# A change to a kernel

A Trainium2 kernel in raw Bass. Each change is traced through the code before it is run; then its result is given, and at the end why.

## The inputs

From the reference program:

~~~python
kernel_name = 'mk_hybrid_d1_jaxref_r8_f1d7cb'
~~~

The reference program's inputs, by name, type and shape:

~~~text
L0_attn_a_hidden_states: float32 [1, 2048, 256]
L0_attn_a_Wq: float32 [256, 384]
L0_attn_a_Wk: float32 [256, 384]
L0_attn_a_Wv: float32 [256, 384]
L0_attn_a_Wa: float32 [256, 6]
L0_attn_a_Wb: float32 [256, 6]
L0_attn_a_Wg: float32 [256, 384]
L0_attn_a_Wo: float32 [384, 256]
L0_attn_a_conv_q: float32 [384, 4]
L0_attn_a_conv_k: float32 [384, 4]
L0_attn_a_conv_v: float32 [384, 4]
L0_attn_a_rms_w: float32 [64]
L0_attn_b_Wq: float32 [256, 256]
L0_attn_b_Wkv: float32 [256, 64]
L0_attn_b_Wk: float32 [64, 256]
L0_attn_b_Wv: float32 [64, 256]
L0_attn_b_Wo: float32 [256, 256]
L0_ffn_gate_up_proj: float32 [8, 352, 256]
L0_ffn_down_proj: float32 [8, 256, 176]
L0_ffn_router_w: float32 [8, 256]
~~~

## The kernel

This version passes the check below. Parts that the changes do not touch are left out, as marked.

~~~python
from contextlib import ExitStack
import numpy as np
import concourse.bass as bass
from concourse import mybir
P = 128
F32 = mybir.dt.float32
F32R = mybir.dt.float32r
BF16 = mybir.dt.bfloat16
I32 = mybir.dt.int32
ALU = mybir.AluOpType
ACT = mybir.ActivationFunctionType
AX = mybir.AxisListType
T, D = 2048, 256
KD = D // P
CH = 512
# ... lines 16 to 21 left out
VT, GT = 4, 3
NE, FH = 8, 176
FT = NE * FH // P
HB, HD = 16, 16
LAT = 64
PERSIST = 16
WIN = PERSIST + 2 * P
HG = HB // 2
STK = 3 * HD
# ... lines 31 to 33 left out
def now(it, k=1, n=1):
    return (it + 1) * n + k
def before(it, k=1, n=1):
    return it * n + k
def build(nc, t, out, stop=4):
    ctx = ExitStack()
    with ctx:
        def sb(name, shape, dt=F32):
            return ctx.enter_context(nc.sbuf_tensor(name, shape, dt))
# ... lines 43 to 59 left out
        def xcols(it, t0=0, n=TPC):
# ... lines 61 to 117 left out
        def tail_act(act, tl, it):
            act.wait_ge(tl.xT_ready, now(it + tl.turn0))
            act.activation(xTh[:, :, bass.ds(it * CH + tl.base, CH)], psY[:], ACT.Copy).then_inc(tl.xh_ready, 1)
# ... lines 121 to 126 left out
        with nc.Block() as block:
            @block.sync
            def _(sp):
                sp.dma_start(ident[:], t["ident"]).then_inc(consts_in, 16)
                for c in range(NCH):
                    tiles = slice(c * TPC, (c + 1) * TPC)
                    sp.dma_start(x[:].rearrange("p (t d) -> p t d", d=D)[:, tiles],
                                 t["x"].rearrange("(t p) d -> p t d", p=P)[:, tiles]).then_inc(x_chunk[c], 16)
                rec_load(sp)
# ... lines 136 to 191 left out
def recurrence_weights(nc, ctx, prep, t, sem):
    def sb(name, shape, dt=F32):
        return ctx.enter_context(nc.sbuf_tensor(name, shape, dt))
# ... lines 195 to 229 left out
    def load(sp):
        for dst, src in loads:
            sp.dma_start(dst, src).then_inc(a_in, 16)
    def split_dve(dve):
        n = 0
        def link(ins):
            nonlocal n
            n += 1
            ins.then_inc(prep_dve, 1)
# ... lines 239 to 254 left out
    def split_pool(pool):
        n = 0
        def link(ins):
            nonlocal n
            n += 1
            ins.then_inc(prep_pool, 1)
# ... lines 261 to 270 left out
def recurrence(nc, octx, ctx, wts, x, xTh, xTl, yT, psY, bank, tl, stand, credit, tail_norm_dve, tail_split_dve,
               tail_pool, tail_pe, tail_act, osem, ident, minus_half):
    wfh, wfl, wvh, wvl, wgh, wgl, woh, wol, wabh, wabl, sel, selr, headsum, convv, rmsw, sscale = wts
    with ctx:
        def sb(name, shape, dt=F32):
            return ctx.enter_context(nc.sbuf_tensor(name, shape, dt))
# ... lines 277 to 328 left out
        with nc.Block() as block:
            @block.tensor
            def _(pe):
# ... lines 332 to 353 left out
                def value_or_gate(it, i):
# ... lines 355 to 357 left out
                    if i < VT:
                        mm = project(it, psV[:, i % 2], wvh, wvl, i * P, (i + 1) * P)
                    else:
                        mm = project(it, psV[:, i % 2], wgh, wgl, (i - VT) * P, (i - VT + 1) * P)
                    mm.then_inc(vg_ready, 1)
# ... lines 363 to 420 left out
            def _(act):
                credit(act, (sg_ready, 1), (vg_out, NVG), (abs_ready, 1), (cos_ready, 1), (sin_ready, 1),
                       (sq_ready, GT), (tl.xh_ready, 1))
                def start(it):
# ... lines 425 to 428 left out
                    for i in range(2):
                        act.wait_ge(vg_ready, now(it, i + 1, NVG))
                        act.activation(vraw[:, i, PAD:PAD + CH], psV[:, i % 2], ACT.Copy).then_inc(vg_out, 1)
                def chunk(it, ahead):
                    for i in range(2, VT):
                        act.wait_ge(vg_ready, now(it, i + 1, NVG))
                        act.activation(vraw[:, i, PAD:PAD + CH], psV[:, i % 2], ACT.Copy).then_inc(vg_out, 1)
# ... lines 436 to 550 left out
def ffn_weights(nc, octx, t, sem):
    def sb(name, shape, dt=F32R):
        return octx.enter_context(nc.sbuf_tensor(name, shape, dt))
# ... lines 554 to 560 left out
    half = gu // 2
    with nc.sbuf_tensor("gu_raw", [P, KD, gu], F32) as gu_raw, \
         nc.sbuf_tensor("r_raw", [P, KD, NE], F32) as r_raw, nc.sbuf_tensor("s_raw", [NE, FT, P], F32) as s_raw:
        with nc.Block() as block:
            @block.sync
            def _(sp):
                for k in range(KD):
                    sp.dma_start(gu_raw[:, k], t["wgu"][k * P:(k + 1) * P]).then_inc(f_in if k == 0 else f_in1, 16)
                sp.dma_start(r_raw[:], t["wr"].rearrange("(k p) m -> p k m", p=P)).then_inc(f_small, 16)
                sp.dma_start(s_raw[:], t["selcw"]).then_inc(f_small, 16)
                sp.dma_start(lower[:], t["lower"].broadcast_to([P, NE * NE])).then_inc(f_small, 16)
            @block.scalar
            def _(act):
                act.wait_ge(f_in1, 16)
                act.activation(wguh[:, 1, half:], gu_raw[:, 1, half:], ACT.Copy).then_inc(f_act, 1)
                act.activation(wguh[:, 1, :half], gu_raw[:, 1, :half], ACT.Copy).then_inc(f_act, 1)
            @block.vector
            def _(dve):
# ... lines 579 to 588 left out
                dve.tensor_tensor(wgul[:, 1, :half], gu_raw[:, 1, :half], wguh[:, 1, :half].bitcast(F32), ALU.subtract)
            @block.gpsimd
            def _(pool):
                pool.wait_ge(f_act, 1)
                pool.tensor_tensor(wgul[:, 1, half:], gu_raw[:, 1, half:], wguh[:, 1, half:].bitcast(F32), ALU.subtract)
    return wguh, wgul, wrh, wrl, selcw, lower
def experts(nc, t, wts, x, xTh, xTl, yT, psY, bank, tl, stand, credit, tail_norm_dve, tail_split_dve,
# ... lines 596 to 603 left out
    with ctx:
        def sb(name, shape, dt=F32):
            return ctx.enter_context(nc.sbuf_tensor(name + ph, shape, dt))
# ... lines 607 to 643 left out
        with nc.Block() as block:
            @block.tensor
            def _(pe):
# ... lines 647 to 649 left out
                def project(it, dst, wh, wl, c0, c1):
                    n = 0
                    for k in range(KD):
                        for wt, xx in ((wh, xTh), (wl, xTh), (wh, xTl)):
                            mm = pe.matmul(dst, wt[:, k, c0:c1], xx[:, k, bass.ds(it * CH, CH)],
                                           start=n == 0, stop=n == 3 * KD - 1)
                            n += 1
                    return mm
# ... lines 658 to 663 left out
                def head(it, tail_of=None):
# ... lines 665 to 671 left out
                    for j in range(TPC):
                        mm = pe.transpose(psB[:, 1, j * NE:(j + 1) * NE], lg[:, j * P:(j + 1) * P],
                                          ident[0:NE, 0:NE])
                    mm.then_inc(lgT_ready, 1)
# ... lines 676 to 679 left out
                    for j in range(TPC):
                        mm = pe.transpose(psB[0:NE, 1, j * P:(j + 1) * P], cw[:, j], ident[:])
                    mm.then_inc(cwT_ready, 1)
                def down(it, i):
# ... lines 684 to 688 left out
                    for j in range(TPC):
                        for n, (h, w) in enumerate(((hh, wdh), (hl, wdh), (hh, wdl))):
                            mm = pe.matmul(yT[:, j * D:(j + 1) * D], h[:, i % 2, j * P:(j + 1) * P], w[:, i],
                                           start=i == 0 and n == 0 and j % 2 == 0,
                                           stop=i == FT - 1 and n == 2, skip_group_check=True)
                    mm.then_inc(down_done, 1)
# ... lines 695 to 716 left out
            def _(act):
# ... lines 718 to 724 left out
                def head(it, tail_of=None):
# ... lines 726 to 728 left out
                    act.activation(lg[:], psB[0:NE, 0], ACT.Copy).then_inc(lg_out, 1)
# ... lines 730 to 735 left out
                def tiles(it):
                    r = it + turns
                    for i in range(FT):
                        act.wait_ge(hid_done, now(r, i + 1, FT))
                        act.wait_ge(down_done, now(r, i - 1, FT))
                        act.activation(hh[:, i % 2], hid[:, i % 2], ACT.Copy).then_inc(hh_done, 1)
# ... lines 742 to 751 left out
            def _(sp):
                sp.dma_start(wd_raw[:], t["wd"].rearrange("(k p) m -> p k m", p=P)).then_inc(wd_in, 16)
                if last:
                    for c in range(NCH):
                        rows = slice(c * TPC, (c + 1) * TPC)
                        sp.wait_ge(tl.xl_ready, now(c + tl.turn0))
                        sp.dma_start(out.rearrange("(t p) d -> p t d", p=P)[:, rows],
                                     xcols(c).rearrange("p (t d) -> p t d", d=D)).then_inc(stored, 16)
                    sp.wait_ge(stored, 16 * NCH)
# ... lines 761 to 770 left out
            def _(dve):
# ... lines 772 to 780 left out
                def routing(it, split_of=None):
                    r = it + turns
                    n = 0
                    def step(ins):
                        nonlocal n
                        n += 1
                        ins.then_inc(route, 1)
# ... lines 788 to 853 left out
    g = lambda n: np.asarray(a["L0_attn_a_" + n])
    sel = np.zeros((2 * HA, 4, P), np.float32)
    selr = np.zeros((8, 2, P), np.float32)
    headsum = np.zeros((P, 2, 8), np.float32)
    for u in range(UNITS):
        for p, h in enumerate(heads_of_tile(u)):
            sel[h, u, p] = 1.0
            sel[HA + h, 2 + u, p] = 1.0
            selr[h, u, p] = 1.0
            headsum[p, u, h] = 1.0 / HV
    sscale = np.empty((P, 2), np.float32)
    sscale[:64, 0], sscale[64:, 0] = -TWO_PI, TWO_PI
    sscale[:, 1] = np.pi / 2
    return {
        "x": g("hidden_states").reshape(T, D),
        "ident": np.eye(P, dtype=np.float32),
        "wq": g("Wq")[:, cols_f], "wk": g("Wk")[:, cols_f],
        "cq": g("conv_q")[cols_f].T, "ck": g("conv_k")[cols_f].T, "freq": freq,
        "wv": g("Wv")[:, cols_v], "wg": g("Wg")[:, cols_g], "wo": g("Wo")[cols_g],
        "wab": np.concatenate([g("Wa"), g("Wb")], 1),
        "sel": sel, "selr": selr, "headsum": headsum,
        "convv": g("conv_v")[cols_v].reshape(VT, P, TAPS).transpose(1, 0, 2),
        "rmsw": g("rms_w")[cols_g % HV].reshape(GT, P).T,
        "sscale": sscale,
        **expert_inputs(a), **attention_inputs(a),
    }
def expert_inputs(a):
    gup = np.asarray(a["L0_ffn_gate_up_proj"])
    selcw = np.zeros((NE, FT, P), np.float32)
    for c in range(FT * P):
        selcw[c // FH, c // P, c % P] = 1.0
    lower = (np.arange(NE)[None, :] < np.arange(NE)[:, None]).astype(np.float32).reshape(1, -1)
    return {
        "wgu": np.concatenate([gup[:, :FH].reshape(NE * FH, D), gup[:, FH:].reshape(NE * FH, D)], 0).T,
        "wd": np.asarray(a["L0_ffn_down_proj"]).transpose(0, 2, 1).reshape(NE * FH, D),
        "wr": np.asarray(a["L0_ffn_router_w"]).T,
        "selcw": selcw, "lower": lower,
    }
def attention(nc, t, x, xTh, xTl, xn, stats, meanvar, vareps, rstd, minus_half, bank, sem, ident):
    NB = T // P
    NHC = NB // 2
# ... lines 895 to 901 stand in the diff
    with ctx:
        def sb(name, shape, dt=F32):
            return ctx.enter_context(nc.sbuf_tensor("b_" + name, shape, dt))
# ... lines 905 to 911 stand in the diff
        later = sb("later", [P, P], I32)
        lath, latl = sb("lath", [LAT, 2 * P], F32R), sb("latl", [LAT, 2 * P], F32R)
        qh, ql = sb("qh", [P, KD, 2 * P], F32R), sb("ql", [P, KD, 2 * P], F32R)
        kh, kl = sb("kh", [P, KD, 2 * P], F32R), sb("kl", [P, KD, 2 * P], F32R)
        QS = sb("QS", [P, SLOTS, RING * P], F32R)
# ... lines 917 to 923 stand in the diff
        m = sb("m", [P, 2, SLOTS])
        mp = sb("mp", [P, 2, SLOTS])
        nm = sb("nm", [P, 2, HB])
        nmT = sb("nmT", [HB, 2, P], F32R)
        rinv = sb("rinv", [P, HB])
        on = sb("on", [P, D])
        oTh, oTl = sb("oTh", [P, KD, P], F32R), sb("oTl", [P, KD, P], F32R)
        flat = prob[:].rearrange("p a b c -> p (a b c)")
        raw = {"bkv": flat[:, 0:128].rearrange("p (k c) -> p k c", k=KD),
# ... lines 933 to 938 stand in the diff
        own_s = psS[:].rearrange("p h (i w k) -> p h i w k", i=2, w=2)
        own_t = psT[:].rearrange("p h (i w k) -> p h i w k", i=2, w=2)
        o_heads = psO[:, 0:HB * HV1].rearrange("p (h d) -> p h d", d=HV1)
        w_in = {n: sem("b_in_" + n) for n in shapes}
        mask_in = sem("b_mask_in")
        wh_done, wl_done = sem("b_wh"), sem("b_wl")
        q_pads, k_pads = sem("b_q_pads"), sem("b_k_pads")
        v_ones, kp_zero, vp_zero = sem("b_v_ones"), sem("b_kp_zero"), sem("b_vp_zero")
        masks_done = sem("b_masks")
        kp_done, vp_in = sem("b_kp"), sem("b_vp_in")
        lat_ready, lath_done, latl_done = sem("b_lat"), sem("b_lath"), sem("b_latl")
        q_ready, qh_done, ql_done = sem("b_q"), sem("b_qh"), sem("b_ql")
        k_ready, kh_done, kl_done = sem("b_k"), sem("b_kh"), sem("b_kl")
        v_ready, v_done = sem("b_v"), sem("b_vdone")
        q_in, k_in = [sem("b_q_in0"), sem("b_q_in1")], [sem("b_k_in0"), sem("b_k_in1")]
        s_ready, sel_done, m_done = sem("b_s"), sem("b_sel"), sem("b_m")
        sp_ready, sp_done, nm_done = sem("b_sp"), sem("b_spdone"), sem("b_nm")
        mt_ready, nmt_done, nm_in = sem("b_mt"), sem("b_nmt"), [sem("b_nm_in0"), sem("b_nm_in1")]
        t_ready, e_done, kept = sem("b_t"), sem("b_e"), sem("b_kept")
        tp_ready, ep_done = sem("b_tp"), sem("b_ep")
        pv_done, o_ready = sem("b_pv"), sem("b_o")
        ri_done, on_done = sem("b_ri"), sem("b_on")
        oT_ready, oh_done, ol_done = sem("b_oT"), sem("b_oh"), sem("b_ol")
        y_ready, x_new = sem("b_y"), sem("b_x")
        st_done, mv_done = sem("b_st"), sem("b_mv")
        ve_done, rstd_done = sem("b_ve"), sem("b_rstd")
        xn_done, xT_ready, xh_done, xl_done = sem("b_xn"), sem("b_xT"), sem("b_xh"), sem("b_xl")
        def quad(n, u):
            return NQUAD * n + u
        def halves(n):
            return 96 * (n // 2 + 1)
        def ring(n):
            return slice((n % RING) * P, (n % RING + 1) * P)
        def ring2(hc):
            return slice((2 * hc % RING) * P, (2 * hc % RING + 2) * P)
        def xblk(b):
            return x[:, b * D:(b + 1) * D]
        NSTEP = NQUAD + 1
        PERIODS = NB + 4
        PROJ = {}
        for hc in range(1, NHC):
            PROJ[2 * hc - 2, 0] = ("lat", hc)
            PROJ[2 * hc - 2, 2] = ("q", hc)
            PROJ[2 * hc - 2, 4] = ("k", hc)
            PROJ[2 * hc - 1, 2] = ("v", hc)
        with nc.Block() as block:
            @block.sync
            def _(sp):
# ... lines 987 to 993 stand in the diff
                    if hc == 0:
                        sp.wait_ge(q_pads, 2)
                    if hc >= 3:
                        sp.wait_ge(tp_ready, 2 * hc - 5)
                    for half in range(2):
                        for blk, src in enumerate((qh, ql, qh)):
                            rows = slice(64 * half + HD * blk, 64 * half + HD * blk + HD)
                            sp.dma_start(QS[rows, :, ring2(hc)].bitcast(F32),
                                         src[64 * half:64 * half + 64].bitcast(F32)).then_inc(q_in[hc % 2], 16)
                def stack_k(hc):
                    sp.wait_ge(kl_done, hc + 1)
                    if hc == 0:
                        sp.wait_ge(k_pads, 2)
                    if hc >= 3:
                        sp.wait_ge(tp_ready, 2 * hc - 4)
                    for half in range(2):
                        for blk, src in enumerate((kh, kh, kl)):
                            rows = slice(64 * half + HD * blk, 64 * half + HD * blk + HD)
                            sp.dma_start(KS[rows, :, ring2(hc)].bitcast(F32),
                                         src[64 * half:64 * half + 64].bitcast(F32)).then_inc(k_in[hc % 2], 16)
                def max_rows(n):
                    sp.wait_ge(nmt_done, n + 1)
                    for half in range(2):
                        row = 64 * half + 3 * HD
                        sp.dma_start(QS[row:row + 1, :, ring(n)].bitcast(F32),
                                     nmT[half * SLOTS:(half + 1) * SLOTS, n % 2].bitcast(F32)).then_inc(nm_in[n % 2], 16)
                stack_q(0)
                stack_k(0)
# ... lines 1022 to 1029 stand in the diff
                    hc = n // 2 + 1
                    if hc < NHC:
                        if n % 2 == 0:
                            stack_q(hc)
                        else:
                            stack_k(hc)
            @block.gpsimd
            def _(pool):
# ... lines 1038 to 1043 stand in the diff
                    r = 64 * half
                    pool.tensor_copy(KP[r:r + STK, :, half * PERSIST:(half + 1) * PERSIST],
                                     KS[r:r + STK, :, 0:PERSIST]).then_inc(kp_done, 1)
                    for i in range(NQUAD):
                        c = (2 * i + half) * PERSIST
                        pool.tensor_copy(KPT[r:r + STK + 1].rearrange("p (g i) c -> p g i c", g=2)[:, :, i, c:c + PERSIST],
                                         KS[r:r + STK + 1].rearrange("p (g i) c -> p g i c", g=2)[:, :, i, 0:PERSIST])\
                            .then_inc(kp_done, 1)
                def rstd_of(b):
                    pool.wait_ge(mv_done, b + 1)
                    pool.tensor_scalar(vareps[:, 0:1], meanvar[:, 0, 1:2], EPS, None, ALU.add).then_inc(ve_done, 1)
                    pool.wait_ge(ve_done, b + 1)
                    pool.wait_ge(xn_done, b)
                    pool.tensor_tensor(rstd[:, 0:1], vareps[:, 0:1], minus_half[:, 0:1], ALU.pow).then_inc(rstd_done, 1)
                def keep(b, u):
                    pool.wait_ge(e_done, quad(b, u + 1))
                    halves_of = prob[:, quad(b, u) % 2].rearrange("p h (i w k) -> p (h i) w k", i=2, w=2)
                    if b > 0:
                        pool.affine_select(halves_of[:, :, 0], halves_of[:, :, 0], [[0, 4], [-1, P]], ALU.is_gt, 0.0,
                                           base=0, channel_multiplier=1)
                    pool.affine_select(halves_of[:, :, 1], halves_of[:, :, 1], [[0, 4], [1, P]], ALU.is_ge, 0.0,
                                       base=0, channel_multiplier=-1).then_inc(kept, 1)
                for n in range(PERIODS):
                    b = n - LEAD
                    for u in range(NQUAD):
                        if 0 <= b < NB:
                            keep(b, u)
                        if u == 0 and 0 <= n - 4 < NB:
                            rstd_of(n - 4)
            @block.tensor
            def _(pe):
                def project(dst, name, c0, c1, hc):
                    n = 0
                    for k in range(KD):
                        for w, xx in ((wh, xTh), (wl, xTh), (wh, xTl)):
                            mm = pe.matmul(dst, w[name][:, k, c0:c1], xx[:, k, hc * 2 * P:(hc + 1) * 2 * P],
                                           start=n == 0, stop=n == 3 * KD - 1)
                            n += 1
                    return mm
                def task(what, hc):
                    if what == "lat":
                        if hc == 0:
                            pe.wait_ge(wl_done, 1)
                        else:
                            pe.wait_ge(v_done, hc)
                        project(psJ[0:LAT, 0:2 * P], "bkv", 0, LAT, hc).then_inc(lat_ready, 1)
                    elif what == "q":
# ... lines 1091 to 1093 left out
                        for g in range(KD):
                            mm = project(psJ[:, g * 2 * P:(g + 1) * 2 * P], "bq", g * P, (g + 1) * P, hc)
                        mm.then_inc(q_ready, 1)
                    elif what == "k":
# ... lines 1098 to 1100 left out
                        for g in range(KD):
                            for n, (w, z) in enumerate(((wh, lath), (wl, lath), (wh, latl))):
                                mm = pe.matmul(psJ[:, g * 2 * P:(g + 1) * 2 * P], w["bk"][:, g * P:(g + 1) * P], z[:],
                                               start=n == 0, stop=n == 2)
                        mm.then_inc(k_ready, 1)
                    else:
# ... lines 1107 to 1109 left out
                        for j in range(2):
                            for n, (w, z) in enumerate(((wh, lath), (wl, lath), (wh, latl))):
                                mm = pe.matmul(psJ[:, j * D:(j + 1) * D], z[:, j * P:(j + 1) * P], w["bv"][:],
                                               start=n == 0, stop=n == 2)
                        mm.then_inc(v_ready, 1)
                def scores(n, u):
# ... lines 1116 to 1121 left out
                    if n + u > 0:
                        pe.wait_ge(m_done, quad(n, u))
                    if n == 0:
                        for half in range(2):
                            for i in range(2):
                                pe.matmul(own_s[:, half, i, 1], maskT[:, 1], eye[:], start=i == 0, stop=False,
                                          skip_group_check=True)
                    for i in range(2):
                        for half in range(2):
                            rows = slice(64 * half, 64 * half + STK)
                            q = QS[rows, 2 * u + i, ring(n)]
                            if n == 0:
                                mm = pe.matmul(own_s[:, half, i, 1], q, KS[rows, 2 * u + i, ring(n)],
                                               start=False, stop=True, skip_group_check=True)
                            elif n % RING == 0:
                                pe.matmul(own_s[:, half, i, 0], q, KS[rows, 2 * u + i, ring(n - 1)],
                                          start=True, stop=True)
                                mm = pe.matmul(own_s[:, half, i, 1], q, KS[rows, 2 * u + i, ring(n)],
                                               start=True, stop=True)
                            else:
                                both = slice(ring(n - 1).start, ring(n).stop)
                                mm = pe.matmul(psS[:, half, 2 * i * P:2 * (i + 1) * P], q, KS[rows, 2 * u + i, both],
                                               start=True, stop=True)
                    mm.then_inc(s_ready, 1)
                def scores_persist(n):
                    pe.wait_ge(m_done, quad(n, NQUAD))
                    if n == 1:
                        pe.wait_ge(kp_done, 2 * (NQUAD + 1))
                        pe.matmul(psS[:, 0, 0:2 * P], maskT[:, 1],
                                  eye[:, 0:PERSIST].unsqueeze(1).broadcast_to([P, HB, PERSIST]), start=True, stop=True)
                    for s in range(SLOTS):
                        mm = pe.matmul(psS[:, 0, s * 2 * PERSIST:(s + 1) * 2 * PERSIST], QS[0:64 + STK, s, ring(n)],
                                       KP[0:64 + STK, s], start=n > 1, stop=True, skip_group_check=True)
                    mm.then_inc(sp_ready, 1)
                def transposed(b, u):
                    if u == 0:
                        pe.wait_ge(nm_in[b % 2], 32 * (b // 2 + 1))
                        if b >= 2:
                            pe.wait_ge(ep_done, b - 1)
                    if b + u > 0:
                        pe.wait_ge(e_done, quad(b, u))
                    for i in range(2):
                        for w in range(2):
                            if b == 0 and w == 0:
                                continue
                            for half in range(2):
                                rows = slice(64 * half, 64 * half + STK + 1)
                                mm = pe.matmul(own_t[:, half, i, w], KS[rows, 2 * u + i, ring(b - 1 + w)],
                                               QS[rows, 2 * u + i, ring(b)], start=True, stop=True)
                    mm.then_inc(t_ready, 1)
                def transposed_persist(b):
                    pe.wait_ge(e_done, quad(b, NQUAD))
                    if b == 1:
                        for g in range(2):
                            pe.matmul(psT[:, 0, g * P:(g + 1) * P], eye8[:].rearrange("p i c -> p (i c)"), maskT[:, 1],
                                      start=g == 0, stop=True, skip_group_check=True)
                    for s in range(SLOTS):
                        g = s // NQUAD
                        mm = pe.matmul(psT[:, 0, g * P:(g + 1) * P], KPT[0:65 + STK, s], QS[0:65 + STK, s, ring(b)],
                                       start=b > 1 and s % NQUAD == 0, stop=s % NQUAD == NQUAD - 1, skip_group_check=True)
                    mm.then_inc(tp_ready, 1)
                def values(b, u):
                    if u == 0:
                        if b % 2 == 0:
                            pe.wait_ge(v_done, b // 2 + 1)
                        if b > 0:
                            pe.wait_ge(on_done, b)
                    pe.wait_ge(kept, quad(b, u + 1))
                    first = u == 0
                    for i in range(2):
                        for half in range(2):
                            h = 2 * (2 * u + i) + half
                            for w in range(2):
# ... lines 1195 to 1201 stand in the diff
                def values_persist(b):
                    pe.wait_ge(ep_done, b)
                    if b == 1:
                        pe.wait_ge(vp_in, 16 * HB // 2)
                    for g in range(2):
                        mm = pe.matmul(psO[:, g * HB // 2 * HV1:(g + 1) * HB // 2 * HV1], pp[:, g * P:(g + 1) * P],
                                       VP[:, g].rearrange("p i d -> p (i d)"), start=False, stop=True, skip_group_check=True)
                    mm.then_inc(o_ready, 1)
                def max_transposed(n):
                    pe.wait_ge(nm_done, n + 1)
                    if n >= 4:
                        pe.wait_ge(xl_done, n - 3)
                    pe.transpose(psX[0:HB, 0:P], nm[:, n % 2], ident[:]).then_inc(mt_ready, 1)
                def out_transposed(b):
                    pe.wait_ge(on_done, b + 1)
                    if b > 0:
                        pe.wait_ge(x_new, b)
                    for k in range(KD):
                        mm = pe.transpose(psY[:, k * P:(k + 1) * P], on[:, k * P:(k + 1) * P], ident[:])
                    mm.then_inc(oT_ready, 1)
                def project_out(b):
                    pe.wait_ge(ol_done, b + 1)
                    if b == 0:
                        pe.wait_ge(wl_done, 5)
                    n = 0
                    for k in range(KD):
                        for oo, w in ((oTh, wh), (oTl, wh), (oTh, wl)):
                            mm = pe.matmul(psY[:, D:2 * D], oo[:, k], w["bo"][:, k], start=n == 0, stop=n == 3 * KD - 1)
                            n += 1
                    mm.then_inc(y_ready, 1)
                def tail_transposed(b):
                    pe.wait_ge(xn_done, b + 1)
                    pe.wait_ge(nmt_done, min(b + 4, NB))
                    for k in range(KD):
                        mm = pe.transpose(psX[:, k * P:(k + 1) * P], xn[:, 0, k * P:(k + 1) * P], ident[:])
                    mm.then_inc(xT_ready, 1)
                for what in ("lat", "q", "k", "v"):
                    task(what, 0)
                pe.wait_ge(masks_done, 3)
                for n in range(PERIODS):
                    b = n - LEAD
                    for u in range(NSTEP):
                        if n < NB:
                            if u < NQUAD:
                                scores(n, u)
                            elif n >= 1:
                                scores_persist(n)
                        if 0 <= b < NB:
                            if u < NQUAD:
                                transposed(b, u)
                            elif b >= 1:
                                transposed_persist(b)
                        if u == 0 and 1 <= b - 1 < NB:
                            values_persist(b - 1)
                        if u >= 1 and 0 <= b < NB:
                            values(b, u - 1)
                        if (n, u) in PROJ:
                            task(*PROJ[n, u])
                        if u == 1 and 0 <= n - 1 < NB:
                            max_transposed(n - 1)
                        if u == 2 and 0 <= n - 3 < NB:
                            out_transposed(n - 3)
                        if u == 3 and 0 <= n - 4 < NB:
                            tail_transposed(n - 4)
                        if u == 4 and 0 <= n - 3 < NB:
                            project_out(n - 3)
            @block.scalar
            def _(act):
                def task(what, hc):
                    if what == "lat":
                        act.wait_ge(lat_ready, hc + 1)
                        if hc > 0:
                            act.wait_ge(v_ready, hc)
                        act.activation(lath[:], psJ[0:LAT, 0:2 * P], ACT.Copy).then_inc(lath_done, 1)
                    elif what == "q":
                        act.wait_ge(q_ready, hc + 1)
                        if hc > 0:
                            act.wait_ge(q_in[(hc - 1) % 2], halves(hc - 1))
                        act.activation(qh[:].rearrange("p k c -> p (k c)"), psJ, ACT.Copy).then_inc(qh_done, 1)
                    elif what == "k":
                        act.wait_ge(k_ready, hc + 1)
                        if hc > 0:
                            act.wait_ge(k_in[(hc - 1) % 2], halves(hc - 1))
                        act.activation(kh[:].rearrange("p k c -> p (k c)"), psJ, ACT.Copy).then_inc(kh_done, 1)
# ... lines 1286 to 1297 stand in the diff
                        act.wait_ge(pv_done, quad(b, u) - 1)
                    dst = prob[:, quad(b, u) % 2]
                    if b == 0:
                        ins = act.activation(dst.rearrange("p h (i w k) -> p h i w k", i=2, w=2)[:, :, :, 1],
                                             own_t[:, :, :, 1], ACT.Exp, scale=SCALE)
                    else:
                        ins = act.activation(dst, psT[:], ACT.Exp, scale=SCALE)
                    ins.then_inc(e_done, 1)
                def expo_persist(b):
                    act.wait_ge(tp_ready, b)
                    if b >= 2:
                        act.wait_ge(o_ready, b - 1)
                    act.activation(pp[:], psT[:, 0, 0:2 * P], ACT.Exp, scale=SCALE).then_inc(ep_done, 1)
                def max_out(n):
                    act.wait_ge(mt_ready, n + 1)
                    if n >= 2:
                        act.wait_ge(nm_in[n % 2], 32 * (n // 2))
                    act.activation(nmT[:, n % 2], psX[0:HB, 0:P], ACT.Copy).then_inc(nmt_done, 1)
                def out_high(b):
                    act.wait_ge(oT_ready, b + 1)
                    if b > 0:
                        act.wait_ge(y_ready, b)
                    act.activation(oTh[:].rearrange("p k c -> p (k c)"), psY[:, 0:D], ACT.Copy).then_inc(oh_done, 1)
                def tail_high(b):
                    act.wait_ge(xT_ready, b + 1)
                    act.activation(xTh[:, :, b * P:(b + 1) * P], psX[:, 0:D].rearrange("p (k c) -> p k c", k=KD), ACT.Copy)\
                       .then_inc(xh_done, 1)
                for i, n in enumerate(shapes):
                    act.wait_ge(w_in[n], 16)
                    act.activation(wh[n][:], raw[n], ACT.Copy).then_inc(wh_done, 1)
# ... lines 1328 to 1333 stand in the diff
                        if 0 <= b < NB:
                            if u < NQUAD:
                                expo(b, u)
                            elif b >= 1:
                                expo_persist(b)
                        if (n, u) in PROJ:
                            task(*PROJ[n, u])
                        if u == 1 and 0 <= n - 1 < NB:
                            max_out(n - 1)
                        if u == 2 and 0 <= n - 3 < NB:
                            out_high(n - 3)
                        if u == 3 and 0 <= n - 4 < NB:
                            tail_high(n - 4)
            @block.vector
            def _(dve):
                def task(what, hc):
                    if what == "lat":
                        dve.wait_ge(lath_done, hc + 1)
                        dve.tensor_tensor(latl[:], psJ[0:LAT, 0:2 * P], lath[:].bitcast(F32), ALU.subtract).then_inc(latl_done, 1)
                    elif what == "q":
                        dve.wait_ge(qh_done, hc + 1)
                        dve.tensor_tensor(ql[:].rearrange("p k c -> p (k c)"), psJ,
                                          qh[:].rearrange("p k c -> p (k c)").bitcast(F32), ALU.subtract).then_inc(ql_done, 1)
                    elif what == "k":
                        dve.wait_ge(kh_done, hc + 1)
                        dve.tensor_tensor(kl[:].rearrange("p k c -> p (k c)"), psJ,
                                          kh[:].rearrange("p k c -> p (k c)").bitcast(F32), ALU.subtract).then_inc(kl_done, 1)
                def maxima(n, u):
                    dve.wait_ge(s_ready, quad(n, u) + 1)
                    if n > 0:
                        dve.copy_predicated(own_s[:, :, :, 1],
                                            later[:].unsqueeze(1).unsqueeze(1).broadcast_to([P, 2, 2, P]),
                                            own_s[:, :, :, 0]).then_inc(sel_done, 1)
                        dve.wait_ge(sel_done, quad(n - 1, u) + 1)
                    dve.tensor_reduce(m[:, :, 2 * u:2 * u + 2], own_s[:, :, :, 1], AX.X, ALU.max).then_inc(m_done, 1)
                def maxima_persist(n):
                    if n >= 2:
                        dve.wait_ge(mt_ready, n - 1)
                    if n == 0:
                        dve.wait_ge(m_done, quad(0, NQUAD))
                        dve.tensor_scalar(nm[:, 0], m[:].rearrange("p h s -> p (h s)"), -1.0, None, ALU.mult).then_inc(nm_done, 1)
                        return
                    dve.wait_ge(sp_ready, n)
                    dve.tensor_reduce(mp[:].rearrange("p h s -> p s h"),
                                      psS[:, 0, 0:2 * P].rearrange("p (s h c) -> p s h c", h=2, c=PERSIST),
                                      AX.X, ALU.max, negate=True).then_inc(sp_done, 1)
                    dve.wait_ge(sp_done, n)
                    dve.scalar_tensor_tensor(nm[:, n % 2], m[:].rearrange("p h s -> p (h s)"), -1.0,
                                             mp[:].rearrange("p h s -> p (h s)"), ALU.mult, ALU.min).then_inc(nm_done, 1)
                def normalize(b):
                    if b == 0:
                        dve.wait_ge(pv_done, NQUAD)
                    else:
                        dve.wait_ge(o_ready, b)
                        dve.wait_ge(oT_ready, b)
                    dve.reciprocal(rinv[:], o_heads[:, :, HD]).then_inc(ri_done, 1)
                    dve.wait_ge(ri_done, b + 1)
                    dve.tensor_tensor(on[:].rearrange("p (h d) -> p h d", d=HD), o_heads[:, :, 0:HD],
                                      rinv[:].unsqueeze(2).broadcast_to([P, HB, HD]), ALU.mult).then_inc(on_done, 1)
                def out_low(b):
                    dve.wait_ge(oh_done, b + 1)
                    dve.tensor_tensor(oTl[:].rearrange("p k c -> p (k c)"), psY[:, 0:D],
                                      oTh[:].rearrange("p k c -> p (k c)").bitcast(F32), ALU.subtract).then_inc(ol_done, 1)
                def add_and_stats(b):
                    dve.wait_ge(y_ready, b + 1)
                    dve.tensor_tensor(xblk(b), psY[:, D:2 * D], xblk(b), ALU.add).then_inc(x_new, 1)
                    dve.wait_ge(x_new, b + 1)
                    dve.bn_stats(stats[:, 0, :], xblk(b)).then_inc(st_done, 1)
                    dve.wait_ge(st_done, b + 1)
                    if b > 0:
                        dve.wait_ge(rstd_done, b)
                    dve.bn_aggr(meanvar[:, 0, :], stats[:, 0, :]).then_inc(mv_done, 1)
                def tail_norm(b):
                    dve.wait_ge(rstd_done, b + 1)
                    if b > 0:
                        dve.wait_ge(xT_ready, b)
                    dve.tensor_scalar(xn[:, 0, :], xblk(b), meanvar[:, 0, 0:1], rstd[:, 0:1], ALU.subtract, ALU.mult)\
                       .then_inc(xn_done, 1)
                def tail_low(b):
                    dve.wait_ge(xh_done, b + 1)
                    dve.tensor_tensor(xTl[:, :, b * P:(b + 1) * P], psX[:, 0:D].rearrange("p (k c) -> p k c", k=KD),
                                      xTh[:, :, b * P:(b + 1) * P].bitcast(F32), ALU.subtract).then_inc(xl_done, 1)
                dve.memset(QS[96:128].bitcast(F32), 0.0).then_inc(q_pads, 1)
                for i, n in enumerate(shapes):
                    dve.wait_ge(wh_done, i + 1)
                    dve.tensor_tensor(wl[n][:], raw[n], wh[n][:].bitcast(F32), ALU.subtract).then_inc(wl_done, 1)
                    if n == "bq":
# ... lines 1421 to 1432 stand in the diff
                    b = n - LEAD
                    for u in range(NSTEP):
                        if n < NB:
                            if u < NQUAD:
                                maxima(n, u)
                            else:
                                maxima_persist(n)
                        if (n, u) in PROJ:
                            task(*PROJ[n, u])
                        if u == 0 and 0 <= n - 4 < NB:
                            add_and_stats(n - 4)
                        if u == 1 and 0 <= n - 3 < NB:
                            normalize(n - 3)
                        if u == 2 and 0 <= n - 4 < NB:
                            tail_norm(n - 4)
                        if u == 3:
                            if 0 <= n - 3 < NB:
                                out_low(n - 3)
                            if 0 <= n - 4 < NB:
                                tail_low(n - 4)
def attention_inputs(a):
    g = lambda n: np.asarray(a["L0_attn_b_" + n])
    r, c = np.arange(P)[:, None], np.arange(P)[None, :]
    mask = np.stack([np.where(r > c, 0.0, MASKED), np.where(r <= c, 0.0, MASKED)], 1)
    order = np.arange(D).reshape(D // 64, 4, HD).transpose(0, 2, 1).reshape(-1)
    heads = [g_ * 8 + half * 4 + j for j in range(4) for g_ in range(2) for half in range(2)]
    byslot = np.concatenate([np.arange(h * HD, (h + 1) * HD) for h in heads])
    return {"bq": g("Wq")[:, order], "bkv": g("Wkv"), "bk": g("Wk")[:, order], "bv": g("Wv")[:, byslot],
            "bo": g("Wo")[byslot],
            "bmask": mask.astype(np.float32), "blater": (c > r).astype(np.int32)}
def kernel(**inputs):
    import concourse.bacc as bacc
    from concourse.bass_utils import run_bass_kernel_spmd
    nc = bacc.Bacc("TRN2", target_bir_lowering=False, num_devices=1)
    arrays = {f"in_{n}": np.ascontiguousarray(v) for n, v in host_inputs(inputs).items()}
    t = {n[3:]: nc.dram_tensor(n, v.shape, mybir.dt.from_np(v.dtype), kind="ExternalInput").ap()
         for n, v in arrays.items()}
    out = nc.dram_tensor("out_dram", (T, D), F32, kind="ExternalOutput").ap()
    build(nc, t, out)
    r = run_bass_kernel_spmd(nc, [arrays], core_ids=[0])
    return r.results[0]["out_dram"].reshape(1, T, D)
~~~

## The check

Each version is built for the chip and then run in the instruction-level simulator with its race detector on. The run must end, and the outputs must be finite and agree with the reference within bounds. A version can fail by a data race, a semaphore race, a deadlock, NaN or inf, wrong values, a read of memory that it has not written, or a refusal by the build. The simulator fills memory that was never written with NaN and refuses most reads of bytes that still belong to an earlier tile.

## Change 1, to the kernel above

~~~diff
--- before.py
+++ after.py
@@ -895,7 +895,9 @@
     RING = 6
     SLOTS = HB // 2
     NQUAD = SLOTS // 2
-    HV1 = HD + 2
+    HV1 = HD + 1
+    PAIR = 2
+    PW = PAIR * HV1
     SCALE = HD ** -0.5
     LEAD = 2
     ctx = ExitStack()
@@ -905,7 +907,6 @@
         shapes = {"bkv": [P, KD, LAT], "bq": [P, KD, D], "bk": [LAT, D], "bv": [LAT, D], "bo": [P, KD, D]}
         wh = {n: sb(n + "h", shapes[n], F32R) for n in shapes}
         wl = {n: sb(n + "l", shapes[n], F32R) for n in shapes}
-        maskf = sb("maskf", [P, 2, P])
         maskT = sb("maskT", [P, 2, P], BF16)
         eye = sb("eye", [P, P], BF16)
         eye8 = sb("eye8", [P, HB // 2, PERSIST], BF16)
@@ -917,7 +918,7 @@
         KS = sb("KS", [P, SLOTS, RING * P], F32R)
         KP = sb("KP", [P, SLOTS, 2 * PERSIST], F32R)
         KPT = sb("KPT", [P, SLOTS, P], F32R)
-        V = sb("V", [P, RING, HB, HV1])
+        V = sb("V", [P, RING, HB, PW])
         VP = sb("VP", [P, 2, HB // 2, HV1])
         prob = sb("prob", [P, 2, 2, 2 * 2 * P])
         pp = sb("pp", [P, 2 * P])
@@ -933,6 +934,7 @@
                "bq": flat[:, 128:640].rearrange("p (k c) -> p k c", k=KD),
                "bk": flat[0:LAT, 640:896], "bv": flat[0:LAT, 896:1152],
                "bo": flat[:, 1152:1664].rearrange("p (k c) -> p k c", k=KD)}
+        maskf = flat[:, 1664:1664 + 2 * P].rearrange("p (w c) -> p w c", w=2)
         psS, psT = bank[0], bank[1]
         psO, psJ = bank[2][:, 0], bank[2][:, 1]
         psY, psX = bank[3][:, 0], bank[3][:, 1]
@@ -987,7 +989,7 @@
                 for n in shapes:
                     sp.dma_start(raw[n], t[n].rearrange("(k p) m -> p k m", p=P) if n in ("bq", "bkv", "bo") else t[n])\
                       .then_inc(w_in[n], 16)
-                sp.dma_start(maskf[:], t["bmask"]).then_inc(mask_in, 16)
+                sp.dma_start(maskf, t["bmask"]).then_inc(mask_in, 16)
                 sp.dma_start(later[:], t["blater"]).then_inc(mask_in, 16)
                 def stack_q(hc):
                     sp.wait_ge(ql_done, hc + 1)
@@ -1022,8 +1024,9 @@
                 sp.wait_ge(v_done, 1)
                 sp.wait_ge(vp_zero, 1)
                 for i in range(HB // 2):
+                    own = slice(i % PAIR * HV1, (i % PAIR + 1) * HV1)
                     sp.dma_start(VP[i * PERSIST:(i + 1) * PERSIST, :, i],
-                                 V[0:PERSIST, 0].rearrange("p (g i) d -> p g i d", g=2)[:, :, i]).then_inc(vp_in, 16)
+                                 V[0:PERSIST, 0].rearrange("p (g i) d -> p g i d", g=2)[:, :, i, own]).then_inc(vp_in, 16)
                 for n in range(PERIODS):
                     if 0 <= n - 1 < NB:
                         max_rows(n - 1)
@@ -1038,6 +1041,12 @@
                 pool.memset(QS[32:64].bitcast(F32), 0.0).then_inc(q_pads, 1)
                 pool.memset(KS[32:64].bitcast(F32), 1.0).then_inc(k_pads, 1)
                 pool.memset(KS[96:128].bitcast(F32), 1.0).then_inc(k_pads, 1)
+                pool.wait_ge(k_pads, 2)
+                pool.memset(V[:], 0.0).then_inc(v_ones, 1)
+                pool.wait_ge(v_ones, 1)
+                for j in range(PAIR):
+                    pool.memset(V[:, :, j:HB:PAIR, j * HV1 + HD:j * HV1 + HD + 1], 1.0).then_inc(v_ones, 1)
+                pool.wait_ge(v_ones, 1 + PAIR)
                 pool.wait_ge(k_in[0], 96)
                 pool.wait_ge(kp_zero, 2)
                 for half in range(2):
@@ -1195,7 +1204,7 @@
                                 if b == 0 and w == 0:
                                     continue
                                 c = (2 * i + w) * P
-                                mm = pe.matmul(o_heads[:, h], prob[:, quad(b, u) % 2, half, c:c + P],
+                                mm = pe.matmul(psO[:, (2 * u + i) * PW:(2 * u + i + 1) * PW], prob[:, quad(b, u) % 2, half, c:c + P],
                                                V[:, (b - 1 + w) % RING, h], start=first, stop=False, skip_group_check=True)
                                 first = False
                     mm.then_inc(pv_done, 1)
@@ -1286,12 +1295,14 @@
                     else:
                         act.wait_ge(v_ready, hc + 1)
                         if hc == 0:
-                            act.wait_ge(v_ones, 1)
+                            act.wait_ge(v_ones, 1 + PAIR)
                         if hc >= 3:
                             act.wait_ge(pv_done, quad(2 * hc - 4, NQUAD))
                         r = 2 * hc % RING
-                        act.activation(V[:, r:r + 2, :, 0:HD],
-                                       psJ.rearrange("p (j h d) -> p j h d", j=2, d=HD), ACT.Copy).then_inc(v_done, 1)
+                        for j in range(PAIR):
+                            ins = act.activation(V[:, r:r + 2, j:HB:PAIR, j * HV1:j * HV1 + HD],
+                                                 psJ.rearrange("p (b h d) -> p b h d", b=2, d=HD)[:, :, j:HB:PAIR], ACT.Copy)
+                        ins.then_inc(v_done, 1)
                 def expo(b, u):
                     act.wait_ge(t_ready, quad(b, u) + 1)
                     if quad(b, u) >= 2:
@@ -1328,6 +1339,7 @@
                 for what in ("lat", "q", "k", "v"):
                     task(what, 0)
                 act.wait_ge(wl_done, 5)
+                act.wait_ge(masks_done, 1)
                 for n in range(PERIODS):
                     b = n - LEAD
                     for u in range(NSTEP):
@@ -1421,12 +1433,11 @@
                         task("lat", 0)
                 task("q", 0)
                 task("k", 0)
-                dve.memset(V[:], 1.0).then_inc(v_ones, 1)
                 dve.memset(KP[:].bitcast(F32), 0.0).then_inc(kp_zero, 1)
                 dve.memset(KPT[:].bitcast(F32), 0.0).then_inc(kp_zero, 1)
                 dve.memset(VP[:], 0.0).then_inc(vp_zero, 1)
                 dve.wait_ge(mask_in, 32)
-                dve.tensor_copy(maskT[:], maskf[:]).then_inc(masks_done, 1)
+                dve.tensor_copy(maskT[:], maskf).then_inc(masks_done, 1)
                 dve.tensor_copy(eye[:], ident[:]).then_inc(masks_done, 1)
                 dve.tensor_copy(eye8[:], ident[:, 0:PERSIST].unsqueeze(1).broadcast_to([P, HB // 2, PERSIST])).then_inc(masks_done, 1)
                 for n in range(PERIODS):
~~~

### Trace

**Step 1. The hunks in order.**
- 895: `HV1` goes 18 → 17; new `PAIR` = 2, `PW` = 34.
- 905: the `maskf` tensor is dropped (1024 B per partition).
- 917: `V` becomes [P, 6, 16, 34]; `VP` becomes [P, 2, 8, 17] through `HV1`.
- 933: `maskf` becomes a view of `prob`, floats 1664 to 1919.
- 987: the mask DMA writes that view.
- 1022: the source of the `VP` DMAs takes the column slice `own`.
- 1038: Pool gains three memsets of `V` and waits on `k_pads` and `v_ones`.
- 1195: the values matmul writes 34 columns of `psO` per head.
- 1286: ACT waits `v_ones` 3, and two activations fill `V`.
- 1328: ACT gains a wait on `masks_done` 1.
- 1421: DVE loses the memset of `V`, and the mask copy reads the view.

**Step 2. Space.** `V` was 6·16·18·4 = 6912 B and is 6·16·34·4 = 13056 B: +6144. `VP` goes 1152 → 1088 B. `maskf` gives back 1024 B. The net growth is 5056 B. A partial sum of the tensors of `attention` is:
- `wh`, `wl` 13312
- `QS`, `KS` 49152
- `KP`, `KPT` 5120
- `V` 13056, `VP` 1088
- `prob` 8192, `pp` 1024
- q/k splits 8192, `lath`/`latl` 2048
- masks and `later` 1536
- `on`, `oTh`, `oTl` 3072

That is 105792 B plus about 1.5 KB of small ones. `x`, `xTh`, `xTl` at 16 KiB each bring it near 156 KB, against about 208 KiB usable. Tensors allocated in left-out lines cannot be added, so the full total cannot be formed, but the visible part leaves some 50 KiB.

**Step 3. The mask view in bounds.** `prob` has 2·2·512 = 2048 floats per partition. The raw weights end at 1664 and the view ends at 1920. There is no overlap with `bo` (1152 to 1663). The shape [P, 2, 128] matches `bmask`.

**Step 4. Can an exponential overwrite the mask before it is copied?** The second quad of b = 0 writes `prob[:, 1]`, floats 1024 to 2047, which cover the view. ACT reaches `expo` only after `act.wait_ge(masks_done, 1)`. The first increment of `masks_done` is the `tensor_copy(maskT[:], maskf)`, and all three increments come from DVE in queue order, so value 1 cannot be made by `eye` or `eye8` first. Pool's `keep` waits `e_done`, behind ACT. The mask DMA itself is complete before the copy, through `mask_in` 32, the sum of both DMAs. The overwrite is ordered.

**Step 5. Does the new ACT wait close a cycle?** DVE must pass `wl`, `task("q", 0)`, `task("k", 0)`, three memsets and `mask_in`. Those need `qh_done` and `kh_done`, which ACT gives in its four initial tasks before this wait. ACT's `v` task needs `v_ready` and `v_ones` 3. Pool gives the latter after its own memsets, behind waits only on `k_pads` and `v_ones`, both fed by Pool itself. `pool.wait_ge(k_in[0], 96)` now comes after the `V` memsets, so the `V` memsets do not depend on `stack_k(0)`. No instruction waits on a later one.

**Step 6. Counts of `v_ones`.** Zero fill: 1. Pool waits 1. Two strided memsets: 3. Pool and ACT wait 3. No printed line has another incrementer now that the DVE one is gone. The zero fill and the ones overlap in bytes, and the wait at 1 orders them. That matters because the Trainium skill's GPSIMD page says consecutive Pool instructions are no barrier between cores.

**Step 7. Contents of `V`.** For j = 0, even heads: values in 0:16, one at 16, zeros at 17:34. For j = 1, heads 1, 3, …, 15: values in 17:33, one at 33, zeros at 0:17. The slice `j:HB:PAIR` gives 8 heads in both cases. The memset operand is [P, 6, 8, 1]. The activation's output `V[:, r:r+2, j:HB:PAIR, j*17:j*17+16]` is [P, 2, 8, 16]. Its input is `psJ` as (2, 16, 16) with heads j::2, also [P, 2, 8, 16]. ACT may read PSUM and write fp32 SBUF, and Pool touches SBUF only. Every byte of `V` is written before use.

**Step 8. Only the second activation increments `v_done`. Can a reader see the first one's half late?** Both run on ACT, whose queue is strict FIFO as the Trainium skill's PSUM page states, but issue order alone does not prove completion. The two have equal sizes, and the increment fires when the second completes. The elements stream through one pipeline, so the first's writes precede the second's last write. The readers of `V` (`values`, the `VP` DMAs) and the PE's next `lat`, which overwrites `psJ`, are all behind that later completion. `keep` has the same form on Pool, with two `affine_select` and one increment. A small doubt remains about how the detector treats it.

**Step 9. The values matmul by hand.** At u = 0, i = 0, half = 0: h = 0, destination columns 0:34. With half = 1: h = 1, same columns, where head 1's values fall on 17:34. In general the destination starts at (2u+i)·34 and head h = 2(2u+i)+half sits at h·17, the same address. The last pair, u = 3, i = 1, is 238:272, and `o_heads` covers 16·17 = 272. It stays in one 512-column bank.

**Step 10. Does the accumulation still start properly?** `first` is true once per b, on the first issued matmul, and clears the bank's bits. Pair 0 then accumulates head 1 onto written columns: head 0's zeros plus head 1's values. Pair 7's first matmul meets clear bits and overwrites, and the rest add. For b = 0 only w = 1 is issued, and `first` still falls on the first issued. The zeros are true zeros and the probabilities are finite, so a neighbour gains exactly 0. The values and the denominators are unchanged.

**Step 11. Persistent part.** `VP[i*16:(i+1)*16, :, i]` is [16, 2, 17]. The source head is 8g+i with parity i % 2, so `own` is 0:17 or 17:34, the right half with its one. Eight DMAs raise `vp_in` to 128, as `16 * HB // 2` asks. The output slices are 0:136 and 136:272, and `VP[:, g]` has 8·17 = 136 columns. All these bits are set by `values(b, ·)`, so `start=False` adds.

**Step 12. Ring reuse.** At hc = 3, ACT writes slots 0 and 1 after `pv_done` ≥ quad(2, 4) = 12. By then blocks 0 and 1 are finished with. PE issues `values_persist(1)`, which waits `vp_in`, before `values(2, ·)`, so the `VP` DMA has read slot 0. The wait stands before both activations.

**Step 13. Weighing.** No fault follows from the printed lines. The riskiest new access is the mask staged inside `prob`, closed by `act.wait_ge(masks_done, 1)`. Next is the two-activation fill with a single increment. Space and acceptance of the strided slices carry a small residue. The forecast is that the version passes.

Verdict before the run: it passes the check (chance of passing: 88 in 100).

### Result

The version passed the check. It also gave the right result on a Trainium2 chip.

## Why change 1 passed

A near version failed with a data race:

~~~text
RaceCondition: Serialization hazard (Pool instruction with Q7 core 4 writing SBUF partitions 64-79 then Pool instruction with Q7 core 0 writing SBUF partitions 64-79): the earlier instruction is Pool instruction #52 and engine Pool is only synchronized with Pool instructions through #50 when the current instruction issues; two Q7 cores both reading, or both writing, the same 16 SBUF partitions at the same time can corrupt data and hang the Pool engine (seen on trn2 hardware). Make the Pool engine wait for the earlier instruction's completion before it issues the current one.
Earlier instruction:
[cut]
~~~

From that version to this one:

~~~diff
--- before.py
+++ after.py
@@ -1047,4 +1047,5 @@
                 for j in range(PAIR):
                     pool.memset(V[:, :, j:HB:PAIR, j * HV1 + HD:j * HV1 + HD + 1], 1.0).then_inc(v_ones, 1)
+                pool.wait_ge(v_ones, 1 + PAIR)
                 pool.wait_ge(k_in[0], 96)
                 pool.wait_ge(kp_zero, 2)
~~~

The easiest place to break is the move of the `V` fill from DVE to Pool, next to Pool copies that start at another partition.

The `V` memsets start at partition 0, so Q7 core 4 writes partitions 64-79. Soon after, `pool.tensor_copy(KP[r:r + STK, ...` runs with `r = 64 * half`. At half = 1 it starts at partition 64, and core 0 writes 64-79. The tensors differ, but the partitions are the same.

`pool.wait_ge(v_ones, 1 + PAIR)` keeps this right: 1 + 2 = 3 is reached only when the zero fill and both strided memsets are complete. The near version lacked only that line. Its message names core 4, then core 0, on 64-79, with Pool synchronized through #50 and not #52. Likely #50 is the zero fill, covered by the wait at 1, #52 the second strided memset, and the current instruction the first half = 1 copy. The waits on `k_in[0]` and `kp_zero` cover no `V` memset.

The mirror case is `pool.wait_ge(k_pads, 2)`: `KS[96:128]` puts core 0 on 96-111, where the `V` memset puts core 6. Its removal was not run.

The deciding rule, two cores both reading, or both writing, the same 16 partitions, comes from the message. That consecutive Pool instructions are no barrier comes from the GPSIMD page of the Trainium skill.

The trace in hindsight. The forecast was right, but its reasons missed the main risk. Step 6 came closest: it counted "Pool and ACT wait 3" and cited the missing barrier between cores, yet applied it only to overlapping bytes of `V`. Its "That matters because" does not hold there: the zero fill and the strided memsets all start at partition 0, so the same core writes the same partitions in each, and the cited rule is about different cores. It never compared start partitions 0 and 64, nor said what Pool's wait at 3 protects.

Step 4 is false in "floats 1024 to 2047": at b = 0 only w = 1 is written, so 1152-1279, 1408-1535, 1664-1791 and 1920-2047; 1664-1791 still meets the mask. Step 9 is false in "the same address": for half = 1 head h sits 17 columns past the destination's start.

The pass settles the doubts on space and strided slices, and step 8's on how the detector treats the single increment. Step 2 rested partly on left-out allocations.

To carry over. When a fill moves onto Pool, compare the start partition of each neighbouring Pool instruction, even on other tensors; if two starts put different Q7 cores on the same 16 partitions, both reading or both writing, look for a Pool wait that covers the earlier one's completion, or an explicit drain, between them.
